# A change to a kernel

A Trainium2 kernel in raw Bass. Each change is traced through the code before it is run; then its result is given, and at the end why.

## The inputs

From the reference program:

~~~python
kernel_name = 'mk_macaron_d1_jaxref_r4_7463c1'
~~~

The reference program's inputs, by name, type and shape:

~~~text
L0_attn_x: float32 [4, 1024, 256]
L0_attn_Wq: float32 [256, 256]
L0_attn_bq: float32 [256]
L0_attn_Wk: float32 [256, 256]
L0_attn_bk: float32 [256]
L0_attn_Wv: float32 [256, 256]
L0_attn_bv: float32 [256]
L0_attn_Wo: float32 [256, 256]
L0_attn_bo: float32 [256]
L0_attn_J_attn: float32 [16, 16, 16]
L0_attn_lambda_attn: float32 []
L0_ffn_Wg: float32 [256, 8]
L0_ffn_W_in: float32 [8, 256, 1024]
L0_ffn_W_out: float32 [8, 512, 256]
~~~

## The kernel

This version passes the check below. Parts that the changes do not touch are left out, as marked.

~~~python
from contextlib import ExitStack
import concourse.bass as bass
from concourse import mybir
F32 = mybir.dt.float32
F32R = mybir.dt.float32r
BF16 = mybir.dt.bfloat16
I32 = mybir.dt.int32
ALU = mybir.AluOpType
ACT = mybir.ActivationFunctionType
AX = mybir.AxisListType
P = 128
BATCH, SEQ, D = 4, 1024, 256
TOK = BATCH * SEQ
NT = TOK // P
KD = D // P
EXP, TOPK, FF = 8, 2, 512
CAP = 1280
ST = CAP // P
KF = FF // P
NK = TOPK * NT
SLOTS = EXP * ST
NOWHERE = 1 << 20
LN_EPS = 1e-5
CHUNKS = [(0, 512), (512, 512), (1024, 256)]
class Kit:
# ... lines 26 to 33 left out
    def part(self, eng):
        eng.sem_inc(self.step_sem("parted"), 1)
    def sb(self, name, shape, dt=F32, ctx=None):
        return (ctx or self.ctx).enter_context(self.nc.sbuf_tensor(name, shape, dt))
# ... lines 38 to 44 left out
        for sems in self.kept.values():
            for sem in sems:
                eng.sem_clear(sem)
    def sem(self, name):
        return self.ctx.enter_context(self.nc.semaphore(name))
    def sems(self, prefix, names):
        return [self.sem(f"{prefix}_{n}") for n in names.split()]
def chain(kit, eng, sem):
    def link(ins):
        kit.steps[sem] = kit.steps.get(sem, 0) + 1
        ins.then_inc(kit.step_sem(sem), 1)
        eng.wait_ge(kit.step_sem(sem), kit.steps[sem])
    return link
def loop_chain(kit, eng, sem, i, steps):
    start = kit.steps.get(sem, 0)
    def link(ins):
        link.done += 1
        ins.then_inc(kit.step_sem(sem), 1)
        eng.wait_ge(kit.step_sem(sem), i * steps + (start + link.done))
    link.done = 0
    return link
def loop_done(kit, sem, link, trips, steps):
    assert link.done == steps
    kit.steps[sem] = kit.steps.get(sem, 0) + trips * steps
# ... lines 69 to 72 left out
        "before_bf": kit.sb("before_bf", [P, P], BF16),
        "ones_bf": kit.sb("ones_bf", [P, P], BF16),
        "mask": kit.sb("mask", [P, QC]),
        "rank": kit.sb("rank", [P, EXP]),
        "rank_i": kit.sb("rank_i", [P, EXP], I32),
        "spots": kit.sb("spots", [P, P]),
        "spots_i": kit.sb("spots_i", [P, P], I32),
        "lane": kit.sb("lane", [P, 1]),
        "lane_i": kit.sb("lane_i", [P, 1], I32),
        "before_tile": kit.sb("before_tile", [NK, NK]),
        "wg": kit.sb("wg", [P, KD, EXP]),
        "x": kit.sb("x_res", [P, NT * D]),
        "stats": kit.sb("stats", [P, NT, 6]),
# ... lines 86 to 91 left out
HP = 32
PACK = 6 * HD
KT = SEQ // P
QC = 512
ZEROS = TOPK * TOK // (8 * P)
def tile_stats(nc, c, t):
# ... lines 98 to 128 stand in the diff
            nc.gpsimd.memset(c["blank"][:], 0.0).then_inc(blank_ready, 1)
            for name, v in (("ident", 0.0), ("before_bf", 1.0), ("ones_bf", 1.0),
                            ("mask", 0.0), ("before_tile", 1.0)):
                link(nc.gpsimd.memset(c[name][:], v))
            link(nc.gpsimd.affine_select(out=c["ident"][:], in_=c["ident"][:], compare_op=ALU.not_equal, fill=1.0,
# ... lines 134 to 138 left out
            link(nc.gpsimd.iota(rank_i[:], pattern=[[-1, EXP]], base=EXP, channel_multiplier=0))
            link(nc.gpsimd.tensor_copy(c["rank"][:], rank_i[:]))
            link(nc.gpsimd.affine_select(out=c["before_tile"][:], in_=c["before_tile"][:], compare_op=ALU.is_ge, fill=0.0,
                                         base=-1, pattern=[[1, NK]], channel_multiplier=-1))
            link(nc.gpsimd.iota(c["spots_i"][:], pattern=[[1, P]], base=0, channel_multiplier=0))
# ... lines 144 to 150 stand in the diff
    link(nc.vector.tensor_scalar(mean, mean, 0.5, None, ALU.mult))
    link(nc.vector.tensor_tensor(a, me, mo, ALU.subtract))
    link(nc.vector.tensor_tensor(a, a, a, ALU.mult))
# ... lines 154 to 160 stand in the diff
    link(nc.vector.tensor_scalar(b, b, -0.5, 1.5, ALU.mult, ALU.add))
    link(nc.vector.tensor_tensor(rstd, a, b, ALU.mult))
NIN, NOUT = KD * 2 * FF, KF * D
W_PARTS = [(z * NIN // 2, (z + 1) * NIN // 2) for z in range(2)] + [(NIN, NIN + NOUT)]
def expert_weights(kit, ctx, r):
    sb = lambda n, dt=F32: kit.sb(f"e{r}_{n}", [P, NIN + NOUT], dt, ctx)
    whole = lambda n: kit.sb(f"e{r}_{n}", [P, SLOTS], I32, ctx)
# ... lines 168 to 178 stand in the diff
    eng.dma_start(weights["raw"][:, NIN:].rearrange("p (k d) -> p k d", k=KF),
                  w_out_dram.rearrange("e (k p) d -> p (e k) d", p=P)[:, bass.ds(e * KF, KF), :]).then_inc(sem, 16)
def route(kit, c, r, w_in_dram, w_out_dram, xn_dram, gates, held):
    nc, x, wg = kit.nc, c["x"], c["wg"]
    CH, R, AHEAD = 2, 4, 2
# ... lines 184 to 189 stand in the diff
        mean, rstd = sb("mean", [P, NT]), sb("rstd", [P, NT])
        tmp = [sb(f"tmp{i}", [P, NT]) for i in range(3)]
# ... lines 192 to 205 stand in the diff
        tp = [ps(f"tp{u}", [P, 512]) for u in range(R)]
# ... lines 207 to 213 stand in the diff
            "tiles_added ranked numbered is_made lane_made within_made column_made piece_read listed list_ready rows_out w_loaded w_split w_rest")
        with nc.Block() as block:
            @block.sync
            def _(sp):
                load_weights(nc.sync, held, w_in_dram, w_out_dram, 0, w_loaded)
                for q in range(NT // 4):
                    sp.wait_ge(normed, (q + 1) * 4)
                    sp.dma_start(xn_dram.rearrange("(t p) d -> p t d", p=P)[:, q * 4:(q + 1) * 4, :],
                                 xn[:, q * 4 * D:(q + 1) * 4 * D].rearrange("p (t d) -> p t d", d=D)).then_inc(rows_out, 16)
                sp.wait_ge(c["zeroed"], 16 * ZEROS)
            @block.gpsimd
            def _(pool):
                link = chain(kit, pool, "pool_step")
                link(nc.gpsimd.iota(number_i[:], pattern=[[1, NK]], base=1, channel_multiplier=0))
# ... lines 228 to 244 stand in the diff
                    nc.vector.tensor_tensor(prob[:], lg[i], wide(den[:]), ALU.subtract).then_inc(centred, 1)
                    dve.wait_ge(powered, i + 1)
                    link(nc.vector.reduce_sum(den[:], prob[:], AX.X))
                    link(nc.vector.reciprocal(den[:], den[:]))
# ... lines 249 to 299 stand in the diff
                link(nc.vector.tensor_scalar(second[:], tile, float(NT + 1), -float(TOK), ALU.is_ge, ALU.mult))
                link(nc.vector.tensor_scalar(row[:], tile, float(P), -float(P), ALU.mult, ALU.add))
                link(nc.vector.tensor_tensor(row[:], row[:], lane, ALU.add))
# ... lines 303 to 319 stand in the diff
                        act.wait_ge(logits_done, t - R + 1)
                    nc.scalar.copy(xnT[t % R][:].rearrange("p k q -> p (k q)"), tp[t % R][:, 0:D]).then_inc(xnT_ready, 1)
# ... lines 322 to 327 stand in the diff
                for t in range(U + AHEAD, U + AHEAD + R):
                    turn(t)
                act.wait_ge(w_loaded, 32)
# ... lines 331 to 342 stand in the diff
                    pe.wait_ge(normed, t + 1)
                    if t >= R:
                        pe.wait_ge(xnT_ready, t - R + 1)
                    for k in range(KD):
                        last = nc.tensor.transpose(tp[t % R][:, k * P:(k + 1) * P], xn[:, t * D + k * P:t * D + (k + 1) * P], c["ident"][:])
                    last.then_inc(tposed, 1)
                def project(t):
                    pe.wait_ge(xnT_ready, t + 1)
# ... lines 351 to 382 stand in the diff
        ps = lambda n, s: kit.ps(f"e{r}_{n}", s, ctx)
        w_raw, w_hi, w_lo = held["raw"], held["hi"], held["lo"]
        slots, slots_in, y_row = held["slots"], held["slots_in"], held["y_row"]
        s_hi, s_lo = sb("s_hi", [P, KD, CAP], F32R), sb("s_lo", [P, KD, CAP], F32R)
# ... lines 387 to 390 left out
        res = [sb(f"res{u}", [P, D]) for u in range(4)]
        tp = ps("tp", [P, KD, 512])
        a_ps = [ps(f"a{u}", [P, 512]) for u in range(2)]
        g_ps = [ps(f"g{u}", [P, 512]) for u in range(2)]
        o_ps = [ps(f"o{u}", [P, 512]) for u in range(2)]
        (w_loaded, w_split, w_rest, s_tposed, s_hi_done, s_lo_done, a_done, g_done, gelu_done, hid_done,
         h_hi_done, h_lo_done, o_done, res_ready) = kit.sems_again(
            "experts", "w_loaded w_split w_rest s_tposed s_hi_done s_lo_done a_done g_done gelu_done hid_done "
            "h_hi_done h_lo_done o_done res_ready")
        y_sent = kit.sems(f"e{r}_y_sent", "0 1 2 3")
        NC, NW = len(CHUNKS), len(W_PARTS)
        w_in_at = lambda w, k, f: w[:, k * 2 * FF + f * P:k * 2 * FF + (f + 1) * P]
        w_out_at = lambda w, k: w[:, NIN + k * D:NIN + (k + 1) * D]
        HID0, O0, RES0, Y0 = 2, 2 * ST, 2, 16
        RB = len(res)
        sent_in = lambda q, n: len([m for m in range(n) if m % RB == q])
        BODY = 2 * ST
# ... lines 408 to 416 left out
        with nc.Block() as block:
            @block.sync
            def _(sp):
                sp.sem_inc(w_rest, NW)
                for e in range(1, EXP):
                    sp.wait_ge(w_rest, e * NW)
                    load_weights(nc.sync, held, w_in_dram, w_out_dram, e, w_loaded)
# ... lines 424 to 434 stand in the diff
                        pool.wait_ge(res_ready, e * ST + j + 1 + RES0)
                        kit.part(pool)
                        b = e % 2 * ST + j
                        at = e * ST + j
                        nc.gpsimd.indirect_dma_start(ydram, bass.IndirectOffsetOnAxis(ap=y_row[:, at:at + 1], axis=0), res[b % RB][:], None,
                                                     bounds_check=last_row, oob_is_err=False).then_inc(y_sent[b % RB], 16)
                for e in range(EXP):
# ... lines 442 to 449 stand in the diff
                    pool.wait_ge(y_sent[q], Y0 + EXP // 2 * SENT)
            @block.vector
            def _(dve):
                dve.sem_inc(o_done, O0)
                def slots_lo(e, ci):
                    c0, n = CHUNKS[ci]
                    dve.wait_ge(s_hi_done, e * NC + ci + 1)
                    nc.vector.tensor_tensor(s_lo[:, :, c0:c0 + n], tp[:, :, 0:n],
                                            s_hi[:, :, c0:c0 + n].bitcast(F32), ALU.subtract).then_inc(s_lo_done, 1)
                def body(i, u, more):
                    e = i * 2 + u
                    def hidden(ci):
                        n = CHUNKS[ci][1]
                        h = (u * NC + ci) % 2
                        c0 = CHUNKS[ci - 2][0] + CHUNKS[ci - 2][1] - (0 if ci >= 2 else CAP)
                        dve.wait_ge(o_done, e * ST + c0 // P + O0)
                        for f in range(KF):
# ... lines 467 to 471 left out
                            nc.vector.tensor_tensor(hid[q][:, 0:n], act_a[q][:, 0:n], g_ps[q][:, 0:n],
                                                    ALU.mult).then_inc(hid_done, 1)
# ... lines 474 to 476 left out
                            nc.vector.tensor_tensor(h_lo[h][:, f, 0:n], hid[q][:, 0:n],
                                                    h_hi[h][:, f, 0:n].bitcast(F32), ALU.subtract).then_inc(h_lo_done, 1)
                    def weights_rest(z):
                        a, b = W_PARTS[z]
                        dve.wait_ge(w_split, e * NW + z + 1)
                        nc.vector.tensor_tensor(w_lo[1 - u][:, a:b], w_raw[:, a:b], w_hi[1 - u][:, a:b].bitcast(F32),
                                                ALU.subtract).then_inc(w_rest, 1)
# ... lines 484 to 499 left out
            def _(act):
                act.sem_inc(hid_done, HID0)
                act.sem_inc(h_lo_done, HID0)
                def slots_hi(e, ci):
                    c0, n = CHUNKS[ci]
                    act.wait_ge(s_tposed, e * NC + ci + 1)
                    nc.scalar.copy(s_hi[:, :, c0:c0 + n], tp[:, :, 0:n]).then_inc(s_hi_done, 1)
                def body(i, u, more):
# ... lines 508 to 516 left out
                    def results(ci):
                        c0, n = CHUNKS[ci]
                        for j in range(c0 // P, (c0 + n) // P):
# ... lines 520 to 522 left out
                            act.wait_ge(y_sent[b % RB], Y0 + SENT * i + b // RB * 16)
                            nc.scalar.copy(res[b % RB][:], o_ps[(u * ST + j) % 2][:, 0:D]).then_inc(res_ready, 1)
                    def weights_high(z):
                        a, b = W_PARTS[z]
                        if z == 0:
                            act.wait_ge(w_loaded, (e + 1) * 32)
                            act.wait_ge(o_done, e * ST + O0)
                        nc.scalar.copy(w_hi[1 - u][:, a:b], w_raw[:, a:b]).then_inc(w_split, 1)
# ... lines 531 to 549 left out
                in_turn(nc.scalar, body)
            @block.tensor
            def _(pe):
                pe.sem_inc(s_lo_done, 1)
# ... lines 554 to 561 stand in the diff
                            at = (c0 // P + j) * D + k * P
                            last = nc.tensor.transpose(tp[:, k, j * P:(j + 1) * P], slots[u][:, at:at + P], c["ident"][:])
                    last.then_inc(s_tposed, 1)
                def body(i, u, more):
                    e = i * 2 + u
                    def up(ci):
                        c0, n = CHUNKS[ci]
                        pe.wait_ge(s_lo_done, e * NC + ci + 2)
                        if ci == 0:
                            pe.wait_ge(w_rest, (e + 1) * NW)
                        for f in range(KF):
# ... lines 573 to 575 left out
                            for half, bank, done in ((0, a_ps, a_done), (KF, g_ps, g_done)):
                                terms = [(w, s, k) for k in range(KD)
                                         for w, s in ((w_hi[u], s_hi), (w_hi[u], s_lo), (w_lo[u], s_hi))]
                                for z, (w, s, k) in enumerate(terms):
                                    last = nc.tensor.matmul(bank[q][:, 0:n], w_in_at(w, k, half + f),
                                                            s[:, k, c0:c0 + n], start=(z == 0),
                                                            stop=(z == len(terms) - 1))
                                last.then_inc(done, 1)
                    def down(ci):
                        c0, n = CHUNKS[ci]
                        h = (u * NC + ci) % 2
                        pe.wait_ge(h_lo_done, e * NC * KF + (ci + 1) * KF + HID0)
                        for j in range(n // P):
# ... lines 589 to 592 left out
                            for z, (w, s, k) in enumerate(terms):
                                last = nc.tensor.matmul(o_ps[(u * ST + c0 // P + j) % 2][:, 0:D],
# ... lines 595 to 612 left out
def combine(kit, c, r, ydram, gates, out_dram, proj=None):
    nc, x = kit.nc, c["x"]
    U, NB = 4, 4
    with ExitStack() as ctx:
        y = [kit.sb(f"c{r}_y{u}", [P, TOPK, U, D], F32, ctx) for u in range(NB)]
        scaled, first, mixed, stored, stats_done = kit.sems_again("combine", "scaled first mixed stored stats_done")
        y_in = kit.sems_again("combine_y_in", "0 1 2 3")
        gate = lambda k, t: gates[:].rearrange("p k t -> p (k t)")[:, bass.ds(t + k * NT, 1)]
        with nc.Block() as block:
            @block.sync
            def _(sp):
# ... lines 624 to 647 left out
            def _(pool):
                with nc.gpsimd.Fori(0, NT // U // NB) as i:
                    for u in range(NB):
                        s = i * NB + u
                        pool.wait_ge(scaled, (s + 1) * U)
                        kit.part(pool)
                        xs = x[:, bass.ds(s * (U * D), U * D)]
                        nc.gpsimd.tensor_tensor(xs, xs, y[u][:, 0, :, :].rearrange("p t d -> p (t d)"), ALU.add).then_inc(first, 1)
            @block.vector
            def _(dve):
# ... lines 658 to 674 left out
                    nc.vector.tensor_tensor(proj["lo"][:], proj["raw"][:], proj["hi"][:].bitcast(F32), ALU.subtract).then_inc(proj["split"], 1)
                    nc.vector.tensor_scalar(proj["bias"][:, 2, :], proj["bias"][:, 0, :], 0.25, None, ALU.mult).then_inc(proj["split"], 1)
            @block.scalar
            def _(act):
                with nc.scalar.Fori(0, NT // U // NB) as i:
                    for u in range(NB):
                        s = i * NB + u
                        act.wait_ge(y_in[u], (i + 1) * 16 * TOPK)
                        for v in range(U):
                            nc.scalar.activation(y[u][:, 0, v, :], y[u][:, 0, v, :], ACT.Copy, scale=gate(0, s * U + v)).then_inc(scaled, 1)
                if proj is not None:
                    act.wait_ge(proj["in"], proj["loads"] * 16)
                    nc.scalar.copy(proj["hi"][:], proj["raw"][:]).then_inc(proj["split"], 1)
PROJ_W = 3 * KD * D
def projections(kit, ctx, w):
    sb = lambda n, s, dt=F32: kit.sb(f"q_{n}", s, dt, ctx)
    proj = {"w": w, "raw": sb("w_raw", [P, PROJ_W + KD * P]), "loads": 3 + 2 * KD + 2 + 1,
            "hi": sb("w_hi", [P, PROJ_W + KD * P], F32R), "lo": sb("w_lo", [P, PROJ_W + KD * P], F32R),
# ... lines 693 to 711 left out
    for t, to, at, n in ((qp, 0, 0, 4 * HD), (qp, 4 * HD, 0, 2 * HD), (kp, 0, 4 * HD, 2 * HD), (kp, 2 * HD, 4 * HD, 4 * HD)):
# ... lines 713 to 722 left out
    U = QC // P
    with ExitStack() as ctx:
        sb = lambda n, s, dt=F32: kit.sb(f"q_{n}", s, dt, ctx)
        ps = lambda n, s: kit.ps(f"q_{n}", s, ctx)
        mean, rstd = sb("mean", [P, NT]), sb("rstd", [P, NT])
        tmp = [sb(f"tmp{i}", [P, NT]) for i in range(3)]
# ... lines 729 to 789 left out
            def _(pool):
                nc.gpsimd.memset(vals[:], 0.0).then_inc(v_ready, 1)
                pool.wait_ge(v_ready, 1)
                nc.gpsimd.memset(vals[:, :, :, HD:HD + 1], 1.0).then_inc(v_ready, 1)
                with nc.gpsimd.Fori(0, 2 * BATCH) as i:
                    for g in range(KD):
                        for n, (name, hi, lo) in enumerate((("q", Q_HI, Q_LO), ("k", K_HI, K_LO), ("tk", TK_HI, TK_LO))):
                            pool.wait_ge(hi_done, i * 10 + g * 5 + (1, 3, 4)[n])
                            nc.gpsimd.tensor_tensor(pack[g][:, lo, :], full[name][g][:], pack[g][:, hi, :].bitcast(F32),
                                                    ALU.subtract).then_inc(pool_lo, 1)
# ... lines 800 to 937 left out
EARLY = (BATCH - 1) * HEADS * 2
def of_heads(o_dram):
    return o_dram.rearrange("g (j r) (a c) -> (g j) r a c", j=GH, a=2)
def attend(kit, c, packs, v_dram, o_dram, inv_dram, bo_dram, group, group_in):
    nc, x = kit.nc, c["x"]
    GROUPS = BATCH * NG
    NB = 3
# ... lines 945 to 952 left out
    UNITS = [(0, 0), (3, 0), (1, 0), (4, 0), (2, 0), (5, 0), (4, 1), (6, 0), (5, 1), (7, 0), (6, 1), (7, 1)]
    NU = len(UNITS)
    with ExitStack() as ctx:
        sb = lambda n, s, dt=F32: kit.sb(f"a_{n}", s, dt, ctx)
        ps = lambda n, s: kit.ps(f"a_{n}", s, ctx)
        tiles = [group] + [group_tiles(kit, ctx, u) for u in range(1, NB)]
# ... lines 959 to 966 left out
        sums = sb("sums", [EARLY, QC])
        s_ps = [ps(f"s{u}", [P, 2 * QC]) for u in range(2)]
        NM = 3
# ... lines 970 to 982 left out
        TURNS = {7: (0, 0), 13: (0, 1), 19: (0, 2), 1: (-1, 3)}
# ... lines 984 to 1014 left out
        with nc.Block() as block:
# ... lines 1016 to 1143 left out
            def _(pe):
# ... lines 1145 to 1191 left out
                def body(i, u, left):
                    g = i * NB + u
                    for s in range(NS):
                        for j in range(GH):
# ... lines 1196 to 1204 left out
                            if s:
                                blocks = STEPS[s - 1][1]
                                when = {1: (3,), 2: (1, 3), 3: (2, 3)}[len(blocks)]
                                part = {j_: blocks[n:n + 1] if n + 1 < len(when) else blocks[n:] for n, j_ in enumerate(when)}.get(j)
# ... lines 1209 to 1227 left out
def project_out(kit, c, o_dram, inv_dram, wo_dram):
    nc, x = kit.nc, c["x"]
    U = QC // P
    with ExitStack() as ctx:
        wo = kit.sb("p_wo", [P, KD, D], F32, ctx)
        sums = kit.sb("p_sums", [P, QC], F32, ctx)
        o, inv, mean = ([kit.sb(f"p_{n}{u}", [P, KD, QC], F32, ctx) for u in range(2)] for n in ("o", "inv", "mean"))
        NY = U
        y_ps = [kit.ps(f"p_y{u}", [P, QC], ctx) for u in range(NY)]
        wo_in, sums_in, inverted, inv_out, averaged, y_done, y_read, stats_done = kit.sems(
# ... lines 1238 to 1241 left out
        with nc.Block() as block:
            @block.sync
            def _(sp):
# ... lines 1245 to 1266 left out
            def _(dve):
                dve.wait_ge(sums_in, 16)
                nc.vector.reciprocal(sums[EARLY:, :], sums[EARLY:, :]).then_inc(inverted, 1)
                with nc.vector.Fori(0, BATCH) as b:
                    def add(half):
                        for u in range(U):
                            t = (b * 2 + half) * U + u
                            dve.wait_ge(y_done, 2 * U + t + 1)
                            xt = x[:, bass.ds(t * D, D)]
                            nc.vector.tensor_tensor(xt, y_ps[u % NY][:, 0:D], xt, ALU.add).then_inc(y_read, 1)
                        for u in range(U):
                            t = (b * 2 + half) * U + u
                            dve.wait_ge(y_read, NY + t + 1)
                            tile_stats(nc, c, t).then_inc(stats_done, 1)
                    add(0)
                    add(1)
                dve.wait_ge(stats_done, NT)
            @block.gpsimd
            def _(pool):
                pool.sem_inc(y_done, 2 * U)
                with nc.gpsimd.Fori(0, BATCH) as b:
                    for half in range(2):
                        pool.wait_ge(o_in[half], (b + 1) * NL * 16)
                        kit.part(pool)
                        pool.wait_ge(y_done, (b * 2 + half + 1) * U)
                        nc.gpsimd.tensor_tensor(mean[half][:], o[half][:], inv[half][:], ALU.mult).then_inc(averaged, 1)
            @block.tensor
            def _(pe):
                pe.wait_ge(wo_in, 16)
                pe.sem_inc(y_read, NY)
                with nc.tensor.Fori(0, BATCH) as b:
                    for half in range(2):
                        i = b * 2 + half
                        pe.wait_ge(averaged, i + 1 + 2)
                        for u in range(U):
                            t = i * U + u
                            pe.wait_ge(y_read, t + 1)
                            for k in range(KD):
                                last = nc.tensor.matmul(y_ps[u % NY][:, 0:D], mean[half][:, k, u * P:(u + 1) * P], wo[:, k, :],
                                                        start=(k == 0), stop=(k == KD - 1))
                            last.then_inc(y_done, 1)
def program(nc, x, w, out):
    with ExitStack() as ctx:
        kit = Kit(nc, ctx)
        c = constants(kit)
        gates = kit.sb("gates", [P, TOPK, NT])
# ... lines 1313 to 1319 stand in the diff
        inv_dram = scratch("inverse_sums", (P, QC))
        def mixture(r):
# ... lines 1322 to 1328 stand in the diff
            mixture(0)
        with ExitStack() as attention:
            group = group_tiles(kit, attention, 0)
            group_in = kit.sem("a_loaded_0")
# ... lines 1333 to 1366 left out
~~~

## The check

Each version is built for the chip and then run in the instruction-level simulator with its race detector on. The run must end, and the outputs must be finite and agree with the reference within bounds. A version can fail by a data race, a semaphore race, a deadlock, NaN or inf, wrong values, a read of memory that it has not written, or a refusal by the build. The simulator fills memory that was never written with NaN and refuses most reads of bytes that still belong to an earlier tile.

## Change 1, to the kernel above

~~~diff
--- before.py
+++ after.py
@@ -98,31 +98,23 @@
     return nc.vector.bn_stats(c["stats"][:].rearrange("p t s -> p (t s)")[:, bass.ds(t * 6, 6)], c["x"][:, bass.ds(t * D, D)])
 def build_constants(kit, c, x_dram, wg_dram, ydram):
     nc = kit.nc
-    stats_done, wg_in, blank_ready = kit.sems("const", "stats_done wg_in blank_ready")
+    wg_in, blank_ready = kit.sems("const", "wg_in blank_ready")
     c["zeroed"] = kit.sem("zeroed")
-    x_in = kit.sems("const_x_in", "0 1 2 3")
+    c["x_in"] = kit.sems("const_x_in", "0 1 2 3")
     rank_i = c["rank_i"]
     with nc.Block() as block:
         @block.sync
         def _(sp):
             xv = x_dram.rearrange("(t p) d -> p t d", p=P)
+            sp.dma_start(c["wg"][:], wg_dram.rearrange("(k p) e -> p k e", p=P)).then_inc(wg_in, 16)
             for q in range(4):
                 n = NT // 4
                 sp.dma_start(c["x"][:, q * n * D:(q + 1) * n * D].rearrange("p (t d) -> p t d", d=D),
-                             xv[:, q * n:(q + 1) * n, :]).then_inc(x_in[q], 16)
-            sp.dma_start(c["wg"][:], wg_dram.rearrange("(k p) e -> p k e", p=P)).then_inc(wg_in, 16)
+                             xv[:, q * n:(q + 1) * n, :]).then_inc(c["x_in"][q], 16)
             sp.wait_ge(blank_ready, 1)
             for q in range(ZEROS):
                 sp.dma_start(ydram[q * 8 * P:(q + 1) * 8 * P, :].rearrange("(p j) c -> p (j c)", p=P), c["blank"][:]).then_inc(c["zeroed"], 16)
             sp.wait_ge(wg_in, 16)
-        @block.vector
-        def _(dve):
-            for q in range(4):
-                dve.wait_ge(x_in[q], 16)
-                with nc.vector.Fori(0, NT // 4 // 4) as i:
-                    for u in range(4):
-                        tile_stats(nc, c, i * 4 + (q * NT // 4 + u)).then_inc(stats_done, 1)
-            dve.wait_ge(stats_done, NT)
         @block.gpsimd
         def _(pool):
             link = chain(kit, pool, "pool_step")
@@ -144,7 +136,7 @@
             link(nc.gpsimd.tensor_copy(c["spots"][:], c["spots_i"][:]))
             link(nc.gpsimd.iota(c["lane_i"][:], pattern=[[0, 1]], base=0, channel_multiplier=1))
             link(nc.gpsimd.tensor_copy(c["lane"][:], c["lane_i"][:]))
-def rstd_of(nc, link, mean, rstd, stats, tmp, root_ready, act_ready):
+def rstd_of(nc, link, mean, rstd, stats, tmp, root_ready, act_ready, turn=1):
     me, qe, mo, qo = stats[:, :, 1], stats[:, :, 2], stats[:, :, 4], stats[:, :, 5]
     a, b, ve = tmp
     link(nc.vector.tensor_tensor(mean, me, mo, ALU.add))
@@ -154,7 +146,7 @@
     link(nc.vector.tensor_tensor(b, qe, qo, ALU.add))
     link(nc.vector.tensor_scalar(b, b, 1.0 / D, LN_EPS, ALU.mult, ALU.add))
     nc.vector.scalar_tensor_tensor(ve, a, 0.25, b, ALU.mult, ALU.add).then_inc(root_ready, 1)
-    nc.vector.wait_ge(act_ready, 1)
+    nc.vector.wait_ge(act_ready, turn)
     link(nc.vector.reciprocal(a, rstd))
     link(nc.vector.tensor_tensor(b, a, a, ALU.mult))
     link(nc.vector.tensor_tensor(b, b, ve, ALU.mult))
@@ -168,11 +160,20 @@
     return {"raw": sb("w_raw"), "hi": [sb(f"w_hi{u}", F32R) for u in range(2)], "lo": [sb(f"w_lo{u}", F32R) for u in range(2)],
             "token": whole("token"), "y_row": whole("y_row"),
             "slots": [kit.sb(f"e{r}_slots{u}", [P, ST * D], F32, ctx) for u in range(2)],
-            "slots_in": kit.sems(f"e{r}_slots_in", "0 1")}
-def gather_slots(pool, held, xn_dram, e, j):
-    at = e * ST + j
-    pool.indirect_dma_start(held["slots"][e % 2][:, j * D:(j + 1) * D], None, xn_dram,
-                            bass.IndirectOffsetOnAxis(ap=held["token"][:, at:at + 1], axis=0)).then_inc(held["slots_in"][e % 2], 16)
+            "slots_in": [kit.sems(f"e{r}_slots_in{u}", "0 1 2") for u in range(2)]}
+def chunk_of(j):
+    return [ci for ci, (c0, n) in enumerate(CHUNKS) if c0 <= j * P < c0 + n][0]
+def gather_slots(pool, held, xn_dram, e):
+    IN_FLIGHT = 2
+    tiles = lambda ci: CHUNKS[ci][1] // P
+    for j in range(ST):
+        if j >= IN_FLIGHT:
+            ci = chunk_of(j - IN_FLIGHT)
+            pool.wait_ge(held["slots_in"][e % 2][ci], (e // 2 * tiles(ci) + j - IN_FLIGHT - CHUNKS[ci][0] // P + 1) * 16)
+        at = e * ST + j
+        pool.indirect_dma_start(held["slots"][e % 2][:, j * D:(j + 1) * D], None, xn_dram,
+                                bass.IndirectOffsetOnAxis(ap=held["token"][:, at:at + 1], axis=0)).then_inc(
+                                    held["slots_in"][e % 2][chunk_of(j)], 16)
 def load_weights(eng, weights, w_in_dram, w_out_dram, e, sem):
     eng.dma_start(weights["raw"][:, 0:NIN].rearrange("p (k f) -> p k f", k=KD),
                   w_in_dram.rearrange("e (k p) f -> p (e k) f", p=P)[:, bass.ds(e * KD, KD), :]).then_inc(sem, 16)
@@ -184,6 +185,7 @@
     U = NT // CH
     PIECES = 4
     N = NK // PIECES
+    HALVES = [slice(0, U), slice(U, NT)] if r == 0 else [slice(0, NT)]
     with ExitStack() as ctx:
         sb = lambda n, s, dt=F32: kit.sb(f"r{r}_{n}", s, dt, ctx)
         ps = lambda n, s: kit.ps(f"r{r}_{n}", s, ctx)
@@ -192,14 +194,14 @@
         xn = sb("xn", [P, NT * D])
         xnT = [sb(f"xnT{u}", [P, KD, P]) for u in range(R)]
         prob, pick = sb("prob", [P, U, EXP]), sb("pick", [P, U, EXP])
-        hot, spot = (sb(n, [P, TOPK, NT, EXP]) for n in ("hot", "spot"))
-        hot_bf = sb("hot_bf", [P, TOPK, NT, EXP], BF16)
+        hot, spot = (sb(n, [P, NK, EXP]) for n in ("hot", "spot"))
+        hot_bf = sb("hot_bf", [P, NK, EXP], BF16)
         earlier = sb("earlier", [NK, NK, EXP], BF16)
-        best, rk, slot, keep, column, within = (sb(n, [P, TOPK, NT]) for n in ("best", "rk", "slot", "keep", "column", "within"))
+        best, rk, slot, keep, column, within = (sb(n, [P, NK]) for n in ("best", "rk", "slot", "keep", "column", "within"))
         slot_i, tile_i, within_i, number_i = (sb(n, [P, NK], I32) for n in ("slot_i", "tile_i", "within_i", "number_i"))
         number = sb("number", [P, NK])
         den, sums = sb("den", [P, U]), sb("sums", [P, NT])
-        is_within = sb("is_within", [P, NK, P], BF16)
+        is_within = [sb(f"is_within{u}", [P, N, P], BF16) for u in range(2)]
         is_column = [sb(f"is_column{u}", [P, N, SLOTS], BF16) for u in range(2)]
         valued = [sb(f"valued{u}", [P, N, 2 * SLOTS], BF16) for u in range(2)]
         row, none, second = sb("row", [P, SLOTS]), sb("none", [P, SLOTS]), sb("second", [P, SLOTS])
@@ -207,7 +209,12 @@
         lg_ps = [ps(f"lg{i}", [P, 512]) for i in range(CH)]
         rank_ps, list_ps = ps("rank", [P, 512]), ps("list", [P, 512])
         lg = [a[:, 0:U * EXP].rearrange("p (t e) -> p t e", e=EXP) for a in lg_ps]
-        listed_ps, per_tile = list_ps[:, 0:2 * SLOTS], list_ps[0:NK, 2 * SLOTS:2 * SLOTS + EXP]
+        listed_ps = list_ps[:, 0:2 * SLOTS]
+        per_tile = [lg_ps[0][0:U, 256:256 + EXP], lg_ps[1][0:NK, 256:256 + EXP]]
+        PLACED = [slice(0, U), slice(U, NK)]
+        rank_of = [lg_ps[0][:, 384:384 + U * EXP], rank_ps[:, 0:(NK - U) * EXP]]
+        assert U == N
+        stats_done = kit.sem(f"r{r}_stats_done")
         (root_ready, root_done, normed, tposed, xnT_ready, logits_done, centred, powered, hot_ready, tiles_counted,
          tiles_added, ranked, numbered, is_made, lane_made, within_made, column_made, piece_read, listed, list_ready, rows_out, w_loaded, w_split, w_rest) = kit.sems_again(
             "route", "root_ready root_done normed tposed xnT_ready logits_done centred powered hot_ready tiles_counted "
@@ -228,17 +235,24 @@
                 nc.gpsimd.tensor_copy(number[:], number_i[:]).then_inc(numbered, 1)
                 pool.wait_ge(rows_out, 16 * (NT // 4))
                 pool.wait_ge(list_ready, 2)
-                for j in range(ST):
-                    gather_slots(nc.gpsimd, held, xn_dram, 0, j)
+                gather_slots(nc.gpsimd, held, xn_dram, 0)
             @block.vector
             def _(dve):
                 link = chain(kit, dve, "dve_step")
-                rstd_of(nc, link, mean[:], rstd[:], c["stats"], [a[:] for a in tmp], root_ready, root_done)
-                for t in range(NT):
-                    nc.vector.tensor_scalar(xn[:, t * D:(t + 1) * D], x[:, t * D:(t + 1) * D], mean[:, t:t + 1],
-                                            rstd[:, t:t + 1], ALU.subtract, ALU.mult).then_inc(normed, 1)
+                def normalize(tiles, part):
+                    rstd_of(nc, link, mean[:, tiles], rstd[:, tiles], c["stats"][:, tiles, :], [a[:, tiles] for a in tmp],
+                            root_ready, root_done, part + 1)
+                    for t in range(NT)[tiles]:
+                        nc.vector.tensor_scalar(xn[:, t * D:(t + 1) * D], x[:, t * D:(t + 1) * D], mean[:, t:t + 1],
+                                                rstd[:, t:t + 1], ALU.subtract, ALU.mult).then_inc(normed, 1)
+                for part, tiles in enumerate(HALVES):
+                    if r == 0:
+                        for t in range(NT)[tiles]:
+                            dve.wait_ge(c["x_in"][t // (NT // 4)], 16)
+                            tile_stats(nc, c, t).then_inc(stats_done, 1)
+                        dve.wait_ge(stats_done, tiles.stop)
+                    normalize(tiles, part)
                 def choose(i):
-                    tiles = slice(i * U, (i + 1) * U)
                     wide = lambda a: a.unsqueeze(2).to_broadcast([P, U, EXP])
                     dve.wait_ge(logits_done, (i + 1) * U)
                     link(nc.vector.reduce_max(den[:], lg[i], AX.X))
@@ -249,51 +263,56 @@
                     link(nc.vector.tensor_tensor(prob[:], prob[:], wide(den[:]), ALU.mult))
                     rank = c["rank"][:].unsqueeze(1).to_broadcast([P, U, EXP])
                     for k in range(TOPK):
-                        link(nc.vector.reduce_max(best[:, k, tiles], prob[:], AX.X))
-                        link(nc.vector.tensor_tensor(pick[:], prob[:], wide(best[:, k, tiles]), ALU.is_ge))
+                        kts = slice(k * NT + i * U, k * NT + (i + 1) * U)
+                        link(nc.vector.reduce_max(best[:, kts], prob[:], AX.X))
+                        link(nc.vector.tensor_tensor(pick[:], prob[:], wide(best[:, kts]), ALU.is_ge))
                         link(nc.vector.tensor_tensor(pick[:], pick[:], rank, ALU.mult))
-                        link(nc.vector.reduce_max(rk[:, k, tiles], pick[:], AX.X))
-                        link(nc.vector.tensor_tensor(hot[:, k, tiles, :], rank, wide(rk[:, k, tiles]), ALU.is_equal))
+                        link(nc.vector.reduce_max(rk[:, kts], pick[:], AX.X))
+                        link(nc.vector.tensor_tensor(hot[:, kts, :], rank, wide(rk[:, kts]), ALU.is_equal))
+                        nc.vector.tensor_copy(hot_bf[:, kts, :], hot[:, kts, :]).then_inc(hot_ready, 1)
                         if k == 0:
-                            link(nc.vector.scalar_tensor_tensor(prob[:], hot[:, 0, tiles, :], -2.0, prob[:], ALU.mult, ALU.add))
-                    nc.vector.tensor_copy(hot_bf[:, :, tiles, :], hot[:, :, tiles, :]).then_inc(hot_ready, 1)
-                choose(0)
-                dve.wait_ge(w_split, 1)
-                nc.vector.tensor_tensor(held["lo"][0][:], held["raw"][:], held["hi"][0][:].bitcast(F32),
-                                        ALU.subtract).then_inc(w_rest, 1)
-                choose(1)
-                flat = lambda a: a[:].rearrange("p k t -> p (k t)")
-                dve.wait_ge(tiles_counted, 1)
-                nc.vector.tensor_tensor(earlier[:], c["before_tile"][:].unsqueeze(2).to_broadcast([NK, NK, EXP]),
-                                        per_tile.unsqueeze(1).to_broadcast([NK, NK, EXP]), ALU.mult).then_inc(tiles_added, 1)
-                dve.wait_ge(ranked, 1)
-                ranks = rank_ps[:].rearrange("p (k t e) -> p k t e", k=TOPK, e=EXP)
-                link(nc.vector.tensor_tensor(spot[:], ranks, hot[:], ALU.mult))
-                link(nc.vector.reduce_sum(slot[:], spot[:], AX.X))
-                link(nc.vector.tensor_copy(slot_i[:], flat(slot)))
-                link(nc.vector.tensor_scalar(within_i[:], slot_i[:], P - 1, None, ALU.bitwise_and))
-                link(nc.vector.tensor_copy(flat(within), within_i[:]))
-                link(nc.vector.tensor_scalar(tile_i[:], slot_i[:], 7, None, ALU.arith_shift_right))
-                link(nc.vector.tensor_copy(flat(column), tile_i[:]))
-                link(nc.vector.scalar_tensor_tensor(column[:], rk[:], -float(ST), column[:], ALU.mult, ALU.add))
-                link(nc.vector.tensor_scalar(keep[:], slot[:], float(CAP), None, ALU.is_lt))
-                link(nc.vector.tensor_scalar(column[:], column[:], float(EXP * ST + SLOTS), None, ALU.add))
-                link(nc.vector.tensor_tensor(column[:], column[:], keep[:], ALU.mult))
-                link(nc.vector.tensor_scalar(column[:], column[:], -float(SLOTS), None, ALU.add))
-                dve.wait_ge(numbered, 1)
-                for z in range(PIECES):
+                            link(nc.vector.scalar_tensor_tensor(prob[:], hot[:, kts, :], -2.0, prob[:], ALU.mult, ALU.add))
+                def place(i):
+                    kts, tiles = PLACED[i], PLACED[i].stop
+                    n = kts.stop - kts.start
+                    dve.wait_ge(tiles_counted, i + 1)
+                    nc.vector.tensor_tensor(earlier[0:tiles, kts, :], c["before_tile"][0:tiles, kts].unsqueeze(2).to_broadcast([tiles, n, EXP]),
+                                            per_tile[i].unsqueeze(1).to_broadcast([tiles, n, EXP]), ALU.mult).then_inc(tiles_added, 1)
+                    dve.wait_ge(ranked, i + 1)
+                    dve.wait_ge(hot_ready, (1, CH * TOPK)[i])
+                    link(nc.vector.tensor_tensor(spot[:, kts, :], rank_of[i].rearrange("p (a e) -> p a e", e=EXP), hot[:, kts, :], ALU.mult))
+                    link(nc.vector.reduce_sum(slot[:, kts], spot[:, kts, :], AX.X))
+                    link(nc.vector.tensor_copy(slot_i[:, kts], slot[:, kts]))
+                    link(nc.vector.tensor_scalar(within_i[:, kts], slot_i[:, kts], P - 1, None, ALU.bitwise_and))
+                    link(nc.vector.tensor_copy(within[:, kts], within_i[:, kts]))
+                    link(nc.vector.tensor_scalar(tile_i[:, kts], slot_i[:, kts], 7, None, ALU.arith_shift_right))
+                    link(nc.vector.tensor_copy(column[:, kts], tile_i[:, kts]))
+                    link(nc.vector.scalar_tensor_tensor(column[:, kts], rk[:, kts], -float(ST), column[:, kts], ALU.mult, ALU.add))
+                    link(nc.vector.tensor_scalar(keep[:, kts], slot[:, kts], float(CAP), None, ALU.is_lt))
+                    link(nc.vector.tensor_scalar(column[:, kts], column[:, kts], float(EXP * ST + SLOTS), None, ALU.add))
+                    link(nc.vector.tensor_tensor(column[:, kts], column[:, kts], keep[:, kts], ALU.mult))
+                    link(nc.vector.tensor_scalar(column[:, kts], column[:, kts], -float(SLOTS), None, ALU.add))
+                def one_hots(z):
                     kts = slice(z * N, (z + 1) * N)
                     if z >= 2:
                         dve.wait_ge(lane_made, z - 1)
                     nc.vector.tensor_tensor(is_column[z % 2][:], c["spots"][:, 0:SLOTS].unsqueeze(1).to_broadcast([P, N, SLOTS]),
-                                            flat(column)[:, kts].unsqueeze(2).to_broadcast([P, N, SLOTS]), ALU.is_equal).then_inc(is_made, 1)
-                    nc.vector.tensor_tensor(is_within[:, kts, :], c["spots"][:].unsqueeze(1).to_broadcast([P, N, P]),
-                                            flat(within)[:, kts].unsqueeze(2).to_broadcast([P, N, P]), ALU.is_equal).then_inc(within_made, 1)
-                    dve.wait_ge(is_made, z + 1)
+                                            column[:, kts].unsqueeze(2).to_broadcast([P, N, SLOTS]), ALU.is_equal).then_inc(is_made, 1)
                     if z >= 2:
                         dve.wait_ge(piece_read, z - 1)
+                    nc.vector.tensor_tensor(is_within[z % 2][:], c["spots"][:].unsqueeze(1).to_broadcast([P, N, P]),
+                                            within[:, kts].unsqueeze(2).to_broadcast([P, N, P]), ALU.is_equal).then_inc(within_made, 1)
+                    dve.wait_ge(is_made, z + 1)
                     nc.vector.tensor_tensor(valued[z % 2][:, :, SLOTS:], is_column[z % 2][:],
                                             number[:, kts].unsqueeze(2).to_broadcast([P, N, SLOTS]), ALU.mult).then_inc(column_made, 1)
+                choose(0)
+                place(0)
+                dve.wait_ge(numbered, 1)
+                one_hots(0)
+                choose(1)
+                place(1)
+                for z in range(1, PIECES):
+                    one_hots(z)
                 dve.wait_ge(listed, 1)
                 lane, tile = listed_ps[:, 0:SLOTS], listed_ps[:, SLOTS:]
                 link(nc.vector.tensor_scalar(none[:], tile, 0.0, float(NOWHERE), ALU.is_equal, ALU.mult))
@@ -303,17 +322,21 @@
                 link(nc.vector.tensor_tensor(second[:], second[:], row[:], ALU.add))
                 nc.vector.tensor_scalar(held["token"][:], second[:], 0.0, None, ALU.max).then_inc(list_ready, 1)
                 nc.vector.tensor_tensor(held["y_row"][:], row[:], none[:], ALU.add).then_inc(list_ready, 1)
+                dve.wait_ge(w_split, 1)
+                nc.vector.tensor_tensor(held["lo"][0][:], held["raw"][:], held["hi"][0][:].bitcast(F32),
+                                        ALU.subtract).then_inc(w_rest, 1)
                 link(nc.vector.tensor_tensor(best[:], best[:], keep[:], ALU.mult))
-                link(nc.vector.tensor_tensor(sums[:], best[:, 0, :], best[:, 1, :], ALU.add))
+                link(nc.vector.tensor_tensor(sums[:], best[:, 0:NT], best[:, NT:], ALU.add))
                 link(nc.vector.tensor_scalar(sums[:], sums[:], 1e-9, None, ALU.max))
                 link(nc.vector.reciprocal(sums[:], sums[:]))
                 link(nc.vector.tensor_scalar(sums[:], sums[:], 0.5, None, ALU.mult))
                 for k in range(TOPK):
-                    link(nc.vector.tensor_tensor(gates[:, k, :], best[:, k, :], sums[:], ALU.mult))
+                    link(nc.vector.tensor_tensor(gates[:, k, :], best[:, k * NT:(k + 1) * NT], sums[:], ALU.mult))
             @block.scalar
             def _(act):
-                act.wait_ge(root_ready, 1)
-                nc.scalar.activation(rstd[:], tmp[2][:], ACT.Sqrt).then_inc(root_done, 1)
+                for part, tiles in enumerate(HALVES):
+                    act.wait_ge(root_ready, part + 1)
+                    nc.scalar.activation(rstd[:, tiles], tmp[2][:, tiles], ACT.Sqrt).then_inc(root_done, 1)
                 def turn(t):
                     act.wait_ge(tposed, t + 1)
                     if t >= R:
@@ -322,6 +345,11 @@
                 def exponentials(i):
                     act.wait_ge(centred, i + 1)
                     nc.scalar.activation(prob[:], prob[:], ACT.Exp).then_inc(powered, 1)
+                def by_lane(z):
+                    act.wait_ge(is_made, z + 1)
+                    if z >= 2:
+                        act.wait_ge(piece_read, z - 1)
+                    nc.scalar.activation(valued[z % 2][:, :, 0:SLOTS], is_column[z % 2][:], ACT.Copy, scale=c["lane"][:, 0:1]).then_inc(lane_made, 1)
                 for t in range(U + AHEAD):
                     turn(t)
                 exponentials(0)
@@ -331,12 +359,10 @@
                 nc.scalar.copy(held["hi"][0][:], held["raw"][:]).then_inc(w_split, 1)
                 for t in range(U + AHEAD + R, NT):
                     turn(t)
+                by_lane(0)
                 exponentials(1)
-                for z in range(PIECES):
-                    act.wait_ge(is_made, z + 1)
-                    if z >= 2:
-                        act.wait_ge(piece_read, z - 1)
-                    nc.scalar.activation(valued[z % 2][:, :, 0:SLOTS], is_column[z % 2][:], ACT.Copy, scale=c["lane"][:, 0:1]).then_inc(lane_made, 1)
+                for z in range(1, PIECES):
+                    by_lane(z)
             @block.tensor
             def _(pe):
                 def transposes(t):
@@ -351,32 +377,43 @@
                     for k in range(KD):
                         last = nc.tensor.matmul(lg[t // U][:, t % U, :], xnT[t % R][:, k, :], wg[:, k, :], start=(k == 0), stop=(k == KD - 1))
                     last.then_inc(logits_done, 1)
+                def count(i):
+                    pe.wait_ge(hot_ready, (1, CH * TOPK)[i])
+                    for e in range(EXP):
+                        last = nc.tensor.matmul(per_tile[i][:, e:e + 1], hot_bf[:, 0:PLACED[i].stop, e], c["ones_bf"][:, 0:1], start=True, stop=True)
+                    last.then_inc(tiles_counted, 1)
+                    nc.tensor.matmul(rank_of[i], c["before_bf"][:], hot_bf[:, PLACED[i], :].rearrange("p a e -> p (a e)"), start=True, stop=False)
+                def rank(i):
+                    tiles = PLACED[i].stop
+                    pe.wait_ge(tiles_added, i + 1)
+                    nc.tensor.matmul(rank_of[i], c["ones_bf"][0:tiles, :], earlier[0:tiles, PLACED[i], :].rearrange("p a e -> p (a e)"),
+                                     start=False, stop=True).then_inc(ranked, 1)
+                def enlist(z):
+                    pe.wait_ge(within_made, z + 1)
+                    pe.wait_ge(column_made, z + 1)
+                    pe.wait_ge(lane_made, z + 1)
+                    for v in range(N):
+                        last = nc.tensor.matmul(listed_ps, is_within[z % 2][:, v, :], valued[z % 2][:, v, :],
+                                                start=(z == 0 and v == 0), stop=(z == PIECES - 1 and v == N - 1))
+                    last.then_inc(piece_read, 1)
                 for t in range(AHEAD):
                     transposes(t)
                 for t in range(NT):
                     if t + AHEAD < NT:
                         transposes(t + AHEAD)
                     project(t)
-                pe.wait_ge(hot_ready, CH)
-                hot_of = hot_bf[:].rearrange("p k t e -> p (k t) e")
-                for e in range(EXP):
-                    last = nc.tensor.matmul(per_tile[:, e:e + 1], hot_of[:, :, e], c["ones_bf"][:, 0:1], start=True, stop=True)
-                last.then_inc(tiles_counted, 1)
-                nc.tensor.matmul(rank_ps[:], c["before_bf"][:], hot_bf[:].rearrange("p k t e -> p (k t e)"), start=True, stop=False)
-                pe.wait_ge(tiles_added, 1)
-                nc.tensor.matmul(rank_ps[:], c["ones_bf"][0:NK, :], earlier[:].rearrange("p a e -> p (a e)"),
-                                 start=False, stop=True).then_inc(ranked, 1)
-                for kt in range(NK):
-                    if kt % N == 0:
-                        pe.wait_ge(within_made, kt // N + 1)
-                        pe.wait_ge(column_made, kt // N + 1)
-                        pe.wait_ge(lane_made, kt // N + 1)
-                    last = nc.tensor.matmul(listed_ps, is_within[:, kt, :], valued[kt // N % 2][:, kt % N, :], start=(kt == 0), stop=(kt == NK - 1))
-                    if kt % N == N - 1:
-                        last.then_inc(piece_read, 1)
+                    if t == U + 5:
+                        count(0)
+                    if t == U + 8:
+                        rank(0)
+                enlist(0)
+                count(1)
+                rank(1)
+                for z in range(1, PIECES):
+                    enlist(z)
                 pe.wait_ge(piece_read, PIECES)
                 pe.sem_inc(listed, 1)
-def experts(kit, c, r, w_in_dram, w_out_dram, xn_dram, ydram, spare, held):
+def experts(kit, c, r, w_in_dram, w_out_dram, xn_dram, ydram, held):
     nc = kit.nc
     with ExitStack() as ctx:
         sb = lambda n, s, dt=F32: kit.sb(f"e{r}_{n}", s, dt, ctx)
@@ -424,11 +461,8 @@
             @block.gpsimd
             def _(pool):
                 last_row = nc.gpsimd.to_reg(TOPK * TOK - 1)
-                link = chain(kit, pool, "pool_step")
                 for q in range(RB):
-                    link(nc.gpsimd.memset(res[q][:], 0.0))
-                for q in range(RB):
-                    nc.gpsimd.dma_start(spare[q], res[q][:, 0:16]).then_inc(y_sent[q], Y0)
+                    pool.sem_inc(y_sent[q], Y0)
                 def send(e, ci):
                     c0, n = CHUNKS[ci]
                     for j in range(c0 // P, (c0 + n) // P):
@@ -442,8 +476,7 @@
                     if e + 1 < EXP:
                         if e:
                             pool.wait_ge(s_tposed, e * NC)
-                        for j in range(ST):
-                            gather_slots(nc.gpsimd, held, xn_dram, e + 1, j)
+                        gather_slots(nc.gpsimd, held, xn_dram, e + 1)
                     for ci in range(NC):
                         send(e, ci)
                 for q in range(RB):
@@ -554,8 +587,7 @@
                 pe.sem_inc(res_ready, RES0)
                 def transposes(e, u, tile, ci):
                     c0, n = CHUNKS[ci]
-                    if ci == 0:
-                        pe.wait_ge(slots_in[u], (tile + 1) * 16 * ST)
+                    pe.wait_ge(slots_in[u][ci], (tile + 1) * 16 * (n // P))
                     pe.wait_ge(s_lo_done, e * NC + ci + 1)
                     for j in range(n // P):
                         for k in range(KD):
@@ -1313,7 +1345,6 @@
         scratch = lambda name, shape: nc.dram_tensor(name, shape, F32, kind="Internal").ap()
         xn_dram = scratch("normalized", (TOK, D))
         ydram = scratch("choice_rows", (TOPK * TOK, D))
-        spare = scratch("spare", (4, P, 16))
         packs = scratch("packs", (BATCH * NG, 8, GH * HD, SEQ))
         v_dram = scratch("values", (BATCH * NG, KT, P, GH * HP))
         o_dram = scratch("attended", (BATCH * NG, P, SEQ))
@@ -1322,7 +1353,7 @@
             with ExitStack() as both:
                 held = expert_weights(kit, both, r)
                 route(kit, c, r, w["W_in"], w["W_out"], xn_dram, gates, held)
-                experts(kit, c, r, w["W_in"], w["W_out"], xn_dram, ydram, spare, held)
+                experts(kit, c, r, w["W_in"], w["W_out"], xn_dram, ydram, held)
         with ExitStack() as first:
             c["blank"] = kit.sb("blank", [P, 8 * D], F32, first)
             build_constants(kit, c, x, w["Wg"], ydram)
~~~

### Trace

1. Hunks in diff order.
 - `build_constants`: the `wg` load moves first, the statistics and their Vector block leave it, and `x_in` becomes `c["x_in"]`.
 - `rstd_of`: gains `turn`.
 - `slots_in`: becomes 2x3 semaphores, and `gather_slots` loops with `IN_FLIGHT = 2`.
 - `route`: gains `HALVES`, flat `[P, NK]` tiles, `is_within` in two slots, and new PSUM homes for `per_tile` and `rank_of`.
 - Vector: statistics, `normalize`, `choose`, `place`, `one_hots`; the `held["lo"]` subtraction moves later.
 - Scalar: two roots and `by_lane`.
 - Tensor: `count`, `rank`, `enlist`.
 - `experts`: the memsets and `spare` DMAs become `sem_inc(y_sent[q], Y0)`; transposes wait per chunk.
 - `program`: drops `spare`.

2. Constants: NT=32, CH=2, U=16, NK=64, N=16, EXP=8, SLOTS=80, ST=10. `assert U == N` holds.

3. Is `x` read before it lands? For t=0..7 the Vector engine waits on `x_in[0]`, and for t=31 on `x_in[3]`, each to 16 with one DMA per semaphore. `stats_done` is then awaited at 16 and 32. `normalize` follows on the same engine. For r=1, `HALVES` is one slice and the statistics come from earlier code as before. Closed by `dve.wait_ge(c["x_in"][t // (NT // 4)], 16)`.

4. Roots: Vector increments `root_ready` to 1, waits for `root_done` 1, normalizes 16 tiles, then repeats at 2. Scalar takes parts 0 and 1 in the same order before `turn`. The `tmp` and `rstd` slices are disjoint. No cycle.

5. `hot_ready`: `choose(0)` brings it to 1 and 2, `choose(1)` to 3 and 4, all from one engine. `count(0)` waits for 1 and reads `hot_bf[:, 0:16]`, written at k=0, i=0. Later copies write 32:48, 16:32 and 48:64. `count(1)` waits for 4. The reads are covered.

6. Can the new order deadlock?
 - At t=21 the Tensor engine waits for `hot_ready` 1. That needs `logits_done` 16 and `powered` 1; Scalar gives the latter after `turn(17)`, so it arrives.
 - At t=24 `rank(0)` waits for `tiles_added` 1, which needs only `tiles_counted` 1.
 - After t=31, `enlist(0)` needs `lane_made` 1. `by_lane(0)` follows all turns and needs `is_made` 1, which precedes `choose(1)`.
 - `exponentials(1)` follows, then `count(1)`, `place(1)`, `rank(1)`.
 - `one_hots(2)` needs `lane_made` 1 and `piece_read` 1; `one_hots(3)` needs 2 and 2. All are available. No cycle.

7. One-hot slots: `is_within[0]` is rewritten at z=2 after `piece_read` >= 1, set by the last matmul of piece 0. `valued[0]` has the same wait on Scalar and Vector. `is_column[0]` waits for `lane_made` 1. Closed.

8. Ranking arithmetic: piece 0 covers flat tiles 0..15 and sums `earlier[0:16, 0:16]`. Piece 1 covers 16..63 with all 64 counts. The column ranges written in `earlier` are disjoint. Widths are 16*8=128 and 48*8=384 fp32, within a bank. The values match the old single pass.

9. Does an open accumulation group lose its bits? `rank_of[0]` starts in `lg_ps[0]` and is finished at t=24. Between, `project` writes `lg[t // U]` with t // U = 1, another bank, and the transposes write `tp`. `count(0)`'s eight starts come before it. `listed_ps` stays open across `count(1)` and `rank(1)`, but `per_tile` has left `list_ps`. Bits survive.

10. Are engines kept apart by bank? The two homes are `lg_ps[0][0:U, 256:256 + EXP]` and `lg_ps[0][:, 384:384 + U * EXP]`. Both lie in the one 2 KiB bank of `lg_ps[0]`, and both touch partitions 0..15, so quadrant 0.
 `count(0)` does `last.then_inc(tiles_counted, 1)` and then, with no wait, `nc.tensor.matmul(rank_of[i], ..., start=True, stop=False)`. Vector, in `place(0)`, does `dve.wait_ge(tiles_counted, i + 1)` and reads `per_tile[0]` to build `earlier`.
 The semaphore reaches 1 when the eighth count matmul completes; the rank matmul has no increment. Nothing orders Vector's read against that matmul's write. The Trainium skill (PSUM page) says two engines on one bank x quadrant collide even at disjoint columns, and asks for guarding by bank rather than address.

11. Does another edge save it? The rank matmul has to precede Vector's read, or follow it. `hot_ready` 1 precedes the matmul but says nothing of its end. Vector's k=1 work often gives the matmul time to finish, which is timing only. `tiles_added` orders only the later `rank(0)` matmul. In the old code `per_tile` sat in `list_ps` and the rank in `rank_ps`. For i=1 the banks also differ: `lg_ps[1]` against `rank_ps`. Only i=0 is exposed. The suspicion stands.

12. `gather_slots`, e=0: j=0 and j=1 are issued, both adding 16 to `slots_in[0][0]`. At j=2 the wait is (0+2-2-0+1)*16 = 16, while up to 32 may arrive. The Trainium skill (DMA page) says 16 engines finish independently and two DMAs in flight on one semaphore can fill each other's count. So the wait does not show that gather 0 has landed. At j=5 the wait is 64 with gathers up to j=4; gather 4 is on the chunk 1 semaphore, so this one is exact. At j=3 and j=4 the waits are 32 and 48 with later chunk 0 gathers in flight, ambiguous again.
 No data depends on it: the Tensor engine waits for `(tile + 1) * 16 * (n // P)`, 64, 64 and 32, the full totals. It is a second fault, a possible semaphore race, met after routing.

13. `y_sent`: Pool's `sem_inc` to 16 precedes its first send. Scalar's first waits need `Y0`=16, which only that increment can give because sends need `res_ready`. `res` is fully written by `nc.scalar.copy(res[b % RB][:], ...)` before its send, so the removed memsets leave no unread hole. The DMA page does advise a DMA semaphore be 0 at first use; here it is 16, and no printed wait is confused by it.

14. Weights and space: `held["lo"][0]` still waits for `w_split` 1 and finishes within the block. `is_within` falls from 16384 to 8192 bytes per partition. Semaphores grow by nine; the full total cannot be formed because lines are left out.

15. Weighing: the shared `lg_ps[0]` bank in `count(0)` is met first, in the first routing, before any gather. The missing order is present on every schedule, though actual overlap depends on timing. The throttle wait of `gather_slots` ranks second. The forecast is an unordered PSUM bank conflict between the first rank matmul and Vector's read of the counts; a semaphore race from step 12 is the next likeliest, and a pass remains possible if neither is caught.

Verdict before the run: it fails with a data race (chance of passing: 27 in 100).

### Result

The version failed with a data race.

~~~text
PsumBankConflict: PSUM bank conflict (core 0): DVE READ(r0_lg0_psum) and the earlier PE WRITE(r0_lg0_psum) both use PSUM bank 4, partitions 0-31, and nothing orders them: the earlier instruction is PE instruction #101 and engine DVE is only synchronized with PE instructions through #100.
Prior Instruction I-791 :  PE Matmult out=[dt.float32@r0_lg0_psum_set+384:[[512, 128], [1, 128]]] in=[dt.bfloat16@r0_hot_bf_set:[[512, 128], [1, 128]], dt.bfloat16@before_bf_set:[[128, 128], [1, 128]]] start_tensor_calc=True stop_tensor_calc=False tile_size=(128, 128) tile_position=(0, 0) 
Current Instruction I-368 : DVE TensorTensor wait:S[route_tiles_counted]>=1 out=[dt.bfloat16@r0_earlier_set:[[512, 16], [1, 128]]] in=[dt.float32@before_tile_set:[[64, 16], [1, 16], [0, 8]], dt.float32@r0_lg0_psum_set+256:[[512, 16], [0, 16], [1, 8]]] op=AluOpType.mult  update:S[route_tiles_added]++1
~~~

## Trying a fix

Steps 10 and 11 found this fault: I-791 is the first rank matmul, PE #101, and I-368's wait covers PE only through #100, the last count matmul. Step 12 found a second, equally unordered wait in `gather_slots`, so the patch mends both.

~~~diff
--- before.py
+++ after.py
@@ -168,7 +168,7 @@
     tiles = lambda ci: CHUNKS[ci][1] // P
     for j in range(ST):
-        if j >= IN_FLIGHT:
-            ci = chunk_of(j - IN_FLIGHT)
-            pool.wait_ge(held["slots_in"][e % 2][ci], (e // 2 * tiles(ci) + j - IN_FLIGHT - CHUNKS[ci][0] // P + 1) * 16)
+        if j >= IN_FLIGHT and j % IN_FLIGHT == 0:
+            ci = chunk_of(j - 1)
+            pool.wait_ge(held["slots_in"][e % 2][ci], (e // 2 * tiles(ci) + j - CHUNKS[ci][0] // P) * 16)
         at = e * ST + j
         pool.indirect_dma_start(held["slots"][e % 2][:, j * D:(j + 1) * D], None, xn_dram,
@@ -382,6 +382,6 @@
                     for e in range(EXP):
                         last = nc.tensor.matmul(per_tile[i][:, e:e + 1], hot_bf[:, 0:PLACED[i].stop, e], c["ones_bf"][:, 0:1], start=True, stop=True)
+                    last = nc.tensor.matmul(rank_of[i], c["before_bf"][:], hot_bf[:, PLACED[i], :].rearrange("p a e -> p (a e)"), start=True, stop=False)
                     last.then_inc(tiles_counted, 1)
-                    nc.tensor.matmul(rank_of[i], c["before_bf"][:], hot_bf[:, PLACED[i], :].rearrange("p a e -> p (a e)"), start=True, stop=False)
                 def rank(i):
                     tiles = PLACED[i].stop
~~~

`tiles_counted` now rises after the rank matmul, and the matmuls complete in order, so the counts are covered too; the clear touches bits, not data. The gathers go in pairs, and each wait asks for everything issued on its semaphore: 32 and 64 for chunks 0 and 1, with no uncounted increment in flight. No semaphore or tile is added and no cycle arises. The open risks are the preset of `y_sent` and the left-out lines. Chance of passing: 77 in 100.

The patched version stopped with an error in the simulator.

~~~text
RuntimeError: Attempt to update semaphore #154 e0_y_sent_0 in software dma but it must start at 0 and instead its value is 16
~~~

### A second try, on top of the first

The bank conflict of the first try is gone: the run now reaches `experts`, where another fault shows that it had hidden. Semaphore #154, `e0_y_sent_0`, holds 16 when a software DMA, the first `indirect_dma_start` of Pool's `send`, is to raise it. The 16 is `Y0`, added by `pool.sem_inc(y_sent[q], Y0)` for each of the four `q`. The change put that line in place of the `spare` DMAs, which themselves raised the semaphores from 0. Scalar's waits and Pool's last wait still count `Y0`. The repair has to make a DMA the first to raise each semaphore. A load from `xn_dram` into `res[q]` does so without `spare` and without the memsets; its source was written and awaited through `rows_out`.

~~~diff
--- before.py
+++ after.py
@@ -463,5 +463,5 @@
                 last_row = nc.gpsimd.to_reg(TOPK * TOK - 1)
                 for q in range(RB):
-                    pool.sem_inc(y_sent[q], Y0)
+                    nc.gpsimd.dma_start(res[q][:, 0:16], xn_dram[0:P, 0:16]).then_inc(y_sent[q], Y0)
                 def send(e, ci):
                     c0, n = CHUNKS[ci]
~~~

Each `y_sent[q]` now starts at 0, reaches 16 by a DMA, and keeps its old totals. Scalar writes `res[q]` only after a wait for at least `Y0`, so the load has landed before the copy and the send comes after it. Both sides of the load have the shape 128 by 16, and no tile or semaphore is added. What remains is a fault further on that this stop hid, or one in left-out lines. Chance of passing: 82 in 100.

The patched version passed the check.

The run confirms that the bank conflict and the refusal at `e0_y_sent_0` are gone; the patched version was not run on a chip. Vector's read now also waits for the rank matmul, which gives up that overlap, and within one expert a pair of gathers starts only when the pair before it has landed. Four DMAs stand again where the `spare` ones were, as loads whose data nothing reads; the memsets stay out. The gather edit was never tested alone, so no run shows that it was needed. Its 32 and 64 hold for the first two experts; later ones add `e // 2 * 64`.

## Why change 1 failed

The deciding rule is that one bank and one 32-partition quadrant serve one engine at a time, whatever the columns; it is in the Trainium skill's PSUM page and in the message. By that page a chip would be harmed when the two accesses overlap: status 1004 and mostly wrong read data. The overlap depends on timing and was not run on a chip. Before the change, `per_tile` in `list_ps` and the ranks in `rank_ps` kept the engines apart.

The fault that the second run reported has its own rule: a semaphore that a software DMA raises must start at 0 at its first DMA use. It is in the second message and in the DMA page that step 13 cites. The `spare` DMAs kept it, because they supplied `Y0` themselves.

The trace in hindsight. The forecast was right. Steps 10 and 11 decided it.

Step 6 is false in "needs only `tiles_counted` 1": Vector also runs the whole k=1 pass of `choose(0)` before `place(0)`. No cycle follows from it.

Step 12 recounts chunk 0 correctly: waits of 16, 32 and 48 with up to 32, 48 and 64 issued, and an exact 64. It leaves out that chunk 1 repeats this at j=6 to 9. An uncounted increment is safe when ordered after the wait or after the counted increments. Here it is ordered after neither, so this is a race; no run showed it. In the patched version each wait demands everything issued so far on its semaphore.

Step 13 named the rule of a DMA semaphore at 0 and then set it aside because no printed wait is confused. The second run refused the preset outright, so that closing was wrong. Step 14's "nine" rests on left-out lines.

To carry over. When PSUM regions are repacked into a shared bank, check that each engine's reads and writes of a bank and quadrant are ordered against those of every other engine, whatever the columns. A matmul issued just after the one that carries the increment is not covered by that increment. When a software DMA that raised a semaphore is replaced by a plain increment, check that the first software DMA left to raise it finds it at 0.
